# Final inverse-W row transform on the tensor engine: contraction split into 64-row halves, issued over pairs of row groups

A Trainium2 kernel in raw Bass, reviewed for correctness before it was run.

## The reference

~~~python
import numpy as np
import jax
import jax.numpy as jnp
def _softmax(x, axis=-1):
    return jax.nn.softmax(x, axis=axis)
def _gelu(x):
    return jax.nn.gelu(x, approximate=True)
def _silu(x):
    return jax.nn.silu(x)
def _sigmoid(x):
    return jax.nn.sigmoid(x)
def _layernorm(x, axis=-1, eps=1e-5):
    m = jnp.mean(x, axis=axis, keepdims=True)
    v = jnp.var(x, axis=axis, keepdims=True)
    return (x - m) / jnp.sqrt(v + eps)
def _scatter_add(tgt, idx, src, axis=0):
    return tgt.at[idx].add(src)
def _segment_sum(src, seg, n):
    return jax.ops.segment_sum(src, seg, n)
kernel_name = 'mk_conv_seq_d1_conv_nhwc768_a81cee'
def setup_inputs(seed: int = 0):
    np.random.seed(seed)
    _w = jnp.asarray
    def _rec_inputs():
        import jax
        import jax.numpy as jnp
        _gk = jax.random.key(seed)
        x = -4.65e-05 + 0.9999 * jax.random.normal(jax.random.fold_in(_gk, 1), (4, 128, 128, 768), jnp.float32)
        return x
    x = _rec_inputs()
    def _L0_conv_setup():
        import jax, jax.numpy as jnp
        import numpy as np
        B, H, W, C = (4, 128, 128, 768)
        NUM_BLOCKS = 8
        BLOCK = C // NUM_BLOCKS
        HSF = 1
        SCALE = 0.02
        LAMBD = 0.01
        HARD_FRAC = 1.0
        def softshrink(v, lambd):
            return jnp.where(v > lambd, v - lambd, jnp.where(v < -lambd, v + lambd, 0.0))
        key = jax.random.key(seed)
        ks = jax.random.split(key, 5)
        return {'x': jax.random.normal(ks[0], (B, H, W, C), dtype=jnp.float32), 'w1': SCALE * jax.random.normal(ks[1], (2, NUM_BLOCKS, BLOCK, BLOCK * HSF), dtype=jnp.float32), 'b1': SCALE * jax.random.normal(ks[2], (2, NUM_BLOCKS, BLOCK * HSF), dtype=jnp.float32), 'w2': SCALE * jax.random.normal(ks[3], (2, NUM_BLOCKS, BLOCK * HSF, BLOCK), dtype=jnp.float32), 'b2': SCALE * jax.random.normal(ks[4], (2, NUM_BLOCKS, BLOCK), dtype=jnp.float32)}
    _L0_conv_all = _L0_conv_setup()
    _L0_conv_in = {k: v for k, v in _L0_conv_all.items() if k in ('w1', 'b1', 'w2', 'b2', )}
    del _L0_conv_all
    return {
        "x": x,
        "L0_conv_w1": _L0_conv_in["w1"],
        "L0_conv_b1": _L0_conv_in["b1"],
        "L0_conv_w2": _L0_conv_in["w2"],
        "L0_conv_b2": _L0_conv_in["b2"],
    }
def reference(x, L0_conv_w1, L0_conv_b1, L0_conv_w2, L0_conv_b2):
    import jax
    import jax.numpy as jnp
    def _L0_conv_ref(x, w1, b1, w2, b2):
        import jax, jax.numpy as jnp
        import numpy as np
        B, H, W, C = (4, 128, 128, 768)
        NUM_BLOCKS = 8
        BLOCK = C // NUM_BLOCKS
        HSF = 1
        SCALE = 0.02
        LAMBD = 0.01
        HARD_FRAC = 1.0
        def softshrink(v, lambd):
            return jnp.where(v > lambd, v - lambd, jnp.where(v < -lambd, v + lambd, 0.0))
        bias = x
        dtype = x.dtype
        xf = jnp.fft.rfft2(x.astype(jnp.float32), axes=(1, 2), norm='ortho')
        b, h, wf, c = xf.shape
        xf = xf.reshape(b, h, wf, NUM_BLOCKS, BLOCK)
        total_modes = H * W // 2 + 1
        kept = min(int(total_modes * HARD_FRAC), wf)
        xr = jnp.real(xf[:, :, :kept])
        xi = jnp.imag(xf[:, :, :kept])
        o1r = jax.nn.relu(jnp.einsum('bhwni,nio->bhwno', xr, w1[0]) - jnp.einsum('bhwni,nio->bhwno', xi, w1[1]) + b1[0])
        o1i = jax.nn.relu(jnp.einsum('bhwni,nio->bhwno', xi, w1[0]) + jnp.einsum('bhwni,nio->bhwno', xr, w1[1]) + b1[1])
        o2r = jnp.einsum('bhwno,noi->bhwni', o1r, w2[0]) - jnp.einsum('bhwno,noi->bhwni', o1i, w2[1]) + b2[0]
        o2i = jnp.einsum('bhwno,noi->bhwni', o1i, w2[0]) + jnp.einsum('bhwno,noi->bhwni', o1r, w2[1]) + b2[1]
        o2r = softshrink(o2r, LAMBD)
        o2i = softshrink(o2i, LAMBD)
        if kept < wf:
            pad = [(0, 0), (0, 0), (0, wf - kept), (0, 0), (0, 0)]
            o2r = jnp.pad(o2r, pad)
            o2i = jnp.pad(o2i, pad)
        xc = (o2r + 1j * o2i).reshape(b, h, wf, c)
        out = jnp.fft.irfft2(xc, s=(H, W), axes=(1, 2), norm='ortho').astype(dtype)
        return out + bias
    def _gn(v, G=32, eps=1e-5):
        B_, H_, W_, C_ = v.shape
        g = v.reshape(B_, H_, W_, G, C_ // G)
        m = jnp.mean(g, axis=(1, 2, 4), keepdims=True)
        s = jnp.var(g, axis=(1, 2, 4), keepdims=True)
        return ((g - m) / jnp.sqrt(s + eps)).reshape(v.shape)
    def _ln_c(v, eps=1e-6):
        m = jnp.mean(v, axis=-1, keepdims=True)
        s = jnp.var(v, axis=-1, keepdims=True)
        return (v - m) / jnp.sqrt(s + eps)
    def _ln_t(v, eps=1e-5):
        m = jnp.mean(v, axis=-1, keepdims=True)
        s = jnp.var(v, axis=-1, keepdims=True)
        return (v - m) / jnp.sqrt(s + eps)
    def _to_tokens(v):
        B_, H_, W_, C_ = v.shape
        return v.reshape(B_, H_ * W_, C_)
    def _from_tokens(t, like):
        return t.reshape(like.shape)
    x = _L0_conv_ref(x, L0_conv_w1, L0_conv_b1, L0_conv_w2, L0_conv_b2)
    return x
_drawn_inputs = setup_inputs
def setup_inputs(seed=0):
    import zlib
    import numpy as np
    out = dict(_drawn_inputs(seed))
    spreads = {}
    factors = {'L0_conv_b1': 8.0}
    for name, (base, spread) in spreads.items():
        noise = np.random.default_rng([zlib.crc32(name.encode()), seed]).standard_normal(out[name].shape)
        drawn = base * np.exp(spread * noise) if base else spread * noise
        out[name] = jnp.asarray(drawn.astype(out[name].dtype))
    for name, factor in factors.items():
        out[name] = (out[name] * factor).astype(out[name].dtype)
    return out
~~~

## The kernel before

This version passed the check below.

~~~python
from contextlib import ExitStack
import concourse.bass as bass
from concourse import mybir
ACT = mybir.ActivationFunctionType
ALU = mybir.AluOpType
F32 = mybir.dt.float32
F32R = mybir.dt.float32r
B, H, W, C = 4, 128, 128, 768
NB = 8
CB = C // NB
LAMBD = 0.01
HC = H // 2 + 1
HS = H // 2 - 1
KW = W // 2 + 1
PAIRS = 2
STEPS = B * NB // PAIRS
CG = 4
LINE_SIZES = [CG] * 22 + [3, 2, 2, 1]
LINE_GROUPS = [(sum(LINE_SIZES[:i]), n) for i, n in enumerate(LINE_SIZES)]
NG = len(LINE_GROUPS)
assert sum(LINE_SIZES) == CB and NG % 2 == 0
KU = 3
NU = 1 + (KW - 2) // KU
HG = 5
NF = HC // HG
STORE_AFTER = (1, 3, 5, 7, 9, 11, 12)
LOADS = 4
STORES = 2 * len(STORE_AFTER)
WEIGHT_DMAS = 6
LAG1, LAG2 = 2, 3
WHOLE = (0, 1)
SPLIT = [v for v in range(NU) if v not in WHOLE]
DVE_SPLITS = (2,)
POOL_SPLITS = [v for v in SPLIT if v not in DVE_SPLITS]
SUM_LAST = 0
LOW_BANKS = (NU - 3, NU - 1)
COLS = {}
_at = 0
for _name, _n in (("fwd_w", W), ("fwd_h", 2 * HC), ("inv_h", H), ("inv_w_even", W), ("inv_w_odd", W),
                  ("merge_even", H), ("merge_odd", H)):
    COLS[_name] = (_at, _at + _n)
    _at += _n
TABLE = _at
def transform_table():
    import numpy as np
    def cos(a, b):
        k = np.outer(a, b) % 128
        v = np.cos(2 * np.pi * k / 128)
        v[(k == 32) | (k == 96)] = 0.0
        return v
    def sin(a, b):
        return cos(a, b) * 0 + np.where(np.outer(a, b) % 64 == 0, 0.0, np.sin(2 * np.pi * (np.outer(a, b) % 128) / 128))
    n = np.arange(128)
    kw = np.arange(1, 64)
    kh = np.concatenate([np.arange(0, 65), -np.arange(1, 64)])
    fwd_w = np.zeros((128, 128))
    fwd_w[:, 0] = 1.0
    fwd_w[:, 1] = 1.0 - 2.0 * (n % 2)
    fwd_w[:, 2::2] = cos(n, kw)
    fwd_w[:, 3::2] = -sin(n, kw)
    half = np.arange(0, 65)
    fwd_h = np.concatenate([cos(n, half), sin(n, half)], 1)
    inv_h = np.concatenate([cos(kh, half), sin(kh, kw)], 1)
    inv_even = np.zeros((128, 128))
    inv_even[0] = 1.0
    inv_even[1] = 1.0 - 2.0 * (n % 2)
    inv_even[2::2] = 2.0 * cos(kw, n)
    inv_even[3::2] = -2.0 * sin(kw, n)
    inv_odd = np.zeros((128, 128))
    inv_odd[0] = -1.0
    inv_odd[1] = -(1.0 - 2.0 * (n % 2))
    inv_odd[2::2] = -2.0 * sin(kw, n)
    inv_odd[3::2] = -2.0 * cos(kw, n)
    flip = (kh[:, None] == -kh[None, :]) | ((kh[:, None] + kh[None, :]) == 128)
    eye = np.eye(128)
    merge_even = (eye + flip) / 2
    merge_odd = (eye - flip) / 2
    return np.concatenate([fwd_w / 128, fwd_h, inv_h, inv_even / 128, inv_odd / 128,
                           merge_even, merge_odd], 1).astype(np.float32)
def build(nc, x, w1, b1, w2, b2, table, out):
    with ExitStack() as ctx:
        def sb(name, shape, dt=F32):
            return ctx.enter_context(nc.sbuf_tensor(name, shape, dt))
        def sem(name):
            return ctx.enter_context(nc.semaphore(name))
        tab = sb("tab", [128, TABLE])
        xs = [sb(f"x{p}", [W, H, CB]) for p in range(PAIRS)]
        ydg = sb("ydg", [128, 128, CB])
        w1i = sb("w1i", [CB, CB])
        w1g = sb("w1g", [CB, 3, CB])
        w1hi = sb("w1hi", [CB, 3, CB], F32R)
        w1lo = sb("w1lo", [CB, 3, CB], F32R)
        b1s = sb("b1s", [CB, 2])
        w2r = sb("w2r", [CB + 1, 2, CB])
        w2i = sb("w2i", [CB, 2, CB])
        pcopy = [sb(f"pcopy{j}", [CB, KU, 2 * HC]) for j in range(2)]
        z = [sb(f"z{j}", [CB, 3, KU, H]) for j in range(2)]
        zhi = [sb(f"zhi{j}", [CB, 3, KU, H], F32R) for j in range(2)]
        zlo = [sb(f"zlo{j}", [CB, 3, KU, H], F32R) for j in range(2)]
        tcopy = [sb(f"tcopy{j}", [CB, KU * H]) for j in range(2)]
        hid = [sb(f"hid{j}", [CB + 1, 2, KU * H]) for j in range(2)]
        clamped = [sb(f"clamped{j}", [128, KU, 2 * CB]) for j in range(2)]
        edge = sb("edge", [128, 2, 2, CB])
        vcopy = [sb(f"vcopy{j}", [W, HG, CB]) for j in range(3)]
        ps = ctx.enter_context(nc.psum_tensor("ps", [128, 8, 512], F32))
        fwd_w_loaded = sem("fwd_w_loaded")
        table_loaded = sem("table_loaded")
        ones_set = sem("ones_set")
        x_loaded = [sem(f"x_loaded{p}") for p in range(PAIRS)]
        stored = [sem(f"stored{p}") for p in range(PAIRS)]
        weights_loaded = sem("weights_loaded")
        w1g_ready = sem("w1g_ready")
        w1hi_ready = sem("w1hi_ready")
        w1lo_ready = sem("w1lo_ready")
        line_done = sem("line_done")
        line_act = sem("line_act")
        line_dve = sem("line_dve")
        p_done = sem("p_done")
        q_done = sem("q_done")
        p_copied = sem("p_copied")
        z_ready = sem("z_ready")
        zsum_ready = sem("zsum_ready")
        zhi_ready = sem("zhi_ready")
        zsum_hi_ready = sem("zsum_hi_ready")
        zlo_ready = sem("zlo_ready")
        zlo_dve_ready = sem("zlo_dve_ready")
        zsum_lo_ready = sem("zsum_lo_ready")
        t_done = sem("t_done")
        r_done = sem("r_done")
        mix1_done = sem("mix1_done")
        t_copied = sem("t_copied")
        mixed_ready = sem("mixed_ready")
        hid_ready = sem("hid_ready")
        mix2_done = sem("mix2_done")
        clamp_done = sem("clamp_done")
        shrunk = sem("shrunk")
        merge_done = sem("merge_done")
        merged = sem("merged")
        u_done = sem("u_done")
        v_done = sem("v_done")
        v_copied = sem("v_copied")
        plus_ready = sem("plus_ready")
        minus_ready = sem("minus_ready")
        y_ready = sem("y_ready")
        def mat(name):
            a, b = COLS[name]
            return tab[:, a:b]
        T_BANK, R_BANK, I_BANK, M_BANK = 2, 3, 4, 5
        E_BANK = T_BANK
        M_STEP = 320
        def p_bank(v):
            return {0: M_BANK, 2: M_BANK + 1}.get(v, 0)
        def q_bank(v):
            return 7 if v % 2 else 1
        def mixed2(v, a, b):
            bank = 0 if v in LOW_BANKS else M_BANK
            return ps[:, bank:bank + 2, :].rearrange("p b n -> p (b n)")[:, 0:KU * M_STEP].rearrange(
                "p (k n) -> p k n", k=KU)[:, a:b, 0:2 * CB]
        def split_count(q, v):
            return len(SPLIT) * q + SPLIT.index(v) + 1
        def wait_zlo(engine, q, v):
            if v in DVE_SPLITS:
                engine.wait_ge(zlo_dve_ready, len(DVE_SPLITS) * q + DVE_SPLITS.index(v) + 1)
            else:
                engine.wait_ge(zlo_ready, len(POOL_SPLITS) * q + POOL_SPLITS.index(v) + 1)
        def count(v):
            return KU if v else 2
        def kws(v):
            return 2 + KU * (v - 1) if v else 0
        def line_bank(stage, g):
            return (g + 2) % 8 if stage == 0 else g % 8
        def line_moves(stage, g):
            c, n = LINE_GROUPS[g]
            return ydg[:, :, c:c + n], ps[:, line_bank(stage, g), 0:n * 128].rearrange("p (c k) -> p k c", c=n)
        def odd_rows(g):
            return max(HG * g, 1), min(HG * g + HG, H // 2)
        def mirror(t, a, b):
            return t[:, H - a:H - b:-1, :]
        with nc.Block() as block:
            @block.sync
            def _(sp):
                sp.dma_start(tab[:, 0:W], table[:, 0:W]).then_inc(fwd_w_loaded, 16)
                def load_x(n, b, p):
                    src = x[bass.ds(b, 1), :, :, bass.ds(n * CB, CB)].rearrange("o h w c -> (o w) h c")
                    for i in range(LOADS):
                        rows = slice(i * H // LOADS, (i + 1) * H // LOADS)
                        sp.dma_start(xs[p][:, rows, :], src[:, rows, :]).then_inc(x_loaded[p], 16)
                def load_weights(n):
                    one = bass.ds(n, 1)
                    sp.dma_start(w1g[:, 0, :], w1[0:1, one].rearrange("r o i j -> (r o i) j")).then_inc(weights_loaded, 16)
                    sp.dma_start(w1i[:], w1[1:2, one].rearrange("r o i j -> (r o i) j")).then_inc(weights_loaded, 16)
                    sp.dma_start(b1s[:], b1[:, one].rearrange("r o (i z) -> (o i) r z", z=1)).then_inc(weights_loaded, 16)
                    sp.dma_start(w2r[0:CB], w2[:, one].rearrange("r o i j -> (o i) r j")).then_inc(weights_loaded, 16)
                    sp.dma_start(w2r[CB:CB + 1], b2[:, one].rearrange("r o j -> o r j")).then_inc(weights_loaded, 16)
                    sp.dma_start(w2i[:, 1, :], w2[0:1, one].rearrange("r o i j -> (r o i) j")).then_inc(weights_loaded, 16)
                with nc.allow_non_contiguous_dma(reason="biases, one element per partition"):
                    load_x(0, 0, 0)
                    sp.dma_start(tab[:, W:TABLE], table[:, W:TABLE]).then_inc(table_loaded, 16)
                    load_weights(0)
                    load_x(0, 1, 1)
                    def step(t, last):
                        for p in range(PAIRS):
                            q = t * PAIRS + p
                            if p == PAIRS - 1 and not last:
                                sp.wait_ge(mix2_done, KW * q + KW)
                                load_weights((q + 1) // B)
                            b = q % B
                            dst = out[bass.ds(b, 1), :, :, bass.ds(q // B * CB, CB)].rearrange("o h w c -> (o w) h c")
                            a = 0
                            for g in STORE_AFTER:
                                e = HG * (g + 1)
                                sp.wait_ge(y_ready, NF * q + NF + g + 1)
                                sp.dma_start(dst[:, a:e, :], xs[p][:, a:e, :]).then_inc(stored[p], 16)
                                lo, hi = H - min(e, H // 2) + 1, H - max(a, 1) + 1
                                sp.dma_start(dst[:, lo:hi, :], xs[p][:, lo:hi, :]).then_inc(stored[p], 16)
                                a = e
                            sp.wait_ge(stored[p], (t + 1) * 16 * STORES)
                            if not last:
                                load_x((q + PAIRS) // B, (q + PAIRS) % B, p)
                    with sp.Fori(0, STEPS - 1) as t:
                        step(t, False)
                    step(STEPS - 1, True)
            @block.tensor
            def _(pe):
                def lines(q, p, stage):
                    src = xs[p] if stage == 0 else ydg
                    rhs = mat("fwd_w") if stage == 0 else mat("inv_h")
                    for g in range(NG):
                        bank = line_bank(stage, g)
                        if g >= 8:
                            freed = line_dve if g % 2 else line_act
                            pe.wait_ge(freed, NG * q + stage * (NG // 2) + (g - 8) // 2 + 1)
                        elif stage == 0 and g % 2 == 0:
                            pe.wait_ge(y_ready, NF * q + NF - 4 + g // 2 + 1)
                        c, size = LINE_GROUPS[g]
                        for j in range(size):
                            mm = pe.matmul(ps[:, bank, j * 128:(j + 1) * 128], src[:, :, c + j], rhs,
                                           start=True, stop=True)
                        mm.then_inc(line_done, 1)
                def lines_moved(q, stage):
                    n = NG * q + (stage + 1) * (NG // 2)
                    pe.wait_ge(line_act, n)
                    pe.wait_ge(line_dve, n)
                def fwd_h(q, v):
                    for part in range(2 if v else 1):
                        if part == 0 and v >= 3:
                            pe.wait_ge(p_copied, (NU - 1) * q + v - 1)
                        if part == 1 and v >= 3:
                            pe.wait_ge(z_ready, NU * q + v - 1)
                        bank = (p_bank, q_bank)[part](v)
                        for k in range(count(v)):
                            idx = 2 * (kws(v) + k - 1) + part if v else k
                            mm = pe.matmul(ps[0:CB, bank, k * 2 * HC:(k + 1) * 2 * HC], ydg[:, idx, :], mat("fwd_h"),
                                           start=True, stop=True)
                        mm.then_inc((p_done, q_done)[part], 1)
                def mix1(q, v):
                    if v:
                        pe.wait_ge(mixed_ready, 2 * (NU * q + v))
                    def product(j, bank):
                        o = ps[0:CB, bank, 0:count(v) * H]
                        if v in WHOLE:
                            return pe.matmul(o, w1g[:, j, :], z[v % 2][:, j, 0:count(v), :], start=True, stop=True)
                        hi, lo = zhi[v % 2][:, j, 0:count(v), :], zlo[v % 2][:, j, 0:count(v), :]
                        pe.matmul(o, w1lo[:, j, :], hi, start=True, stop=False)
                        pe.matmul(o, w1hi[:, j, :], lo, start=False, stop=False)
                        return pe.matmul(o, w1hi[:, j, :], hi, start=False, stop=True)
                    def wait_sum():
                        if v in WHOLE:
                            pe.wait_ge(zsum_ready, NU * q + v + 1)
                        else:
                            pe.wait_ge(zsum_lo_ready, split_count(q, v))
                    if v != SUM_LAST:
                        wait_sum()
                        product(0, T_BANK).then_inc(t_done, 1)
                    if v in WHOLE:
                        pe.wait_ge(z_ready, NU * q + v + 1)
                    else:
                        wait_zlo(pe, q, v)
                    product(1, R_BANK).then_inc(r_done, 1)
                    last = product(2, I_BANK)
                    if v == SUM_LAST:
                        wait_sum()
                        last = product(0, T_BANK)
                    last.then_inc(mix1_done, 1)
                def mix2(q, v):
                    pe.wait_ge(hid_ready, NU * q + v + 1)
                    if v == LOW_BANKS[0]:
                        pe.wait_ge(p_copied, (NU - 1) * (q + 1))
                    elif v:
                        pe.wait_ge(shrunk, NU * q + (v - 1 if v > LOW_BANKS[0] else v))
                    for k in range(count(v)):
                        o = mixed2(v, k, k + 1)[:, 0, :]
                        pe.matmul(o, hid[v % 2][:, 0, k * H:(k + 1) * H], w2r[:].rearrange("p r c -> p (r c)"),
                                  start=True, stop=False)
                        pe.matmul(o, hid[v % 2][0:CB, 1, k * H:(k + 1) * H], w2i[:].rearrange("p r c -> p (r c)"),
                                  start=False, stop=True).then_inc(mix2_done, 1)
                def merge(q):
                    pe.wait_ge(shrunk, NU * q + 1)
                    o = ps[:, E_BANK, 0:2 * CB].rearrange("p (k c) -> p k c", k=2)
                    pe.matmul(o, mat("merge_even"), edge[:, :, 0, :], start=True, stop=False)
                    pe.matmul(o, mat("merge_odd"), edge[:, :, 1, :], start=False, stop=True).then_inc(merge_done, 1)
                def rows(q, g):
                    bank = 2 * (g % 4)
                    if g >= 4:
                        pe.wait_ge(y_ready, NF * q + NF + g - 3)
                    a, b = odd_rows(g)
                    pe.matmul(ps[:, bank + 1, 0:(b - a) * CB], mat("inv_w_odd"),
                              ydg[:, HC + a - 1:HC + b - 1, :].rearrange("p h c -> p (h c)"),
                              start=True, stop=True).then_inc(v_done, 1)
                    pe.matmul(ps[:, bank, 0:HG * CB], mat("inv_w_even"),
                              ydg[:, HG * g:HG * g + HG, :].rearrange("p h c -> p (h c)"),
                              start=True, stop=True).then_inc(u_done, 1)
                pe.wait_ge(fwd_w_loaded, 16)
                pe.wait_ge(ones_set, 2)
                with pe.Fori(0, STEPS) as t:
                    for p in range(PAIRS):
                        q = t * PAIRS + p
                        pe.wait_ge(x_loaded[p], (t + 1) * 16 * LOADS)
                        lines(q, p, 0)
                        pe.wait_ge(table_loaded, 16)
                        lines_moved(q, 0)
                        for v in range(NU + LAG2):
                            if v < NU:
                                fwd_h(q, v)
                            if LAG1 < v < NU + LAG1:
                                mix1(q, v - LAG1)
                            if v == LAG1 - 1:
                                if p == 0:
                                    pe.wait_ge(w1hi_ready, t + 1)
                                    pe.wait_ge(w1lo_ready, t + 1)
                                mix1(q, 0)
                            if v >= LAG2:
                                mix2(q, v - LAG2)
                        merge(q)
                        pe.wait_ge(shrunk, NU * q + NU)
                        pe.wait_ge(merged, q + 1)
                        lines(q, p, 1)
                        lines_moved(q, 1)
                        for g in range(NF):
                            rows(q, g)
            @block.scalar
            def _(act):
                def lines(q, stage):
                    for g in range(0, NG, 2):
                        act.wait_ge(line_done, 2 * NG * q + stage * NG + g + 1)
                        act.copy(*line_moves(stage, g)).then_inc(line_act, 1)
                def copy_p(q, v):
                    act.wait_ge(p_done, NU * q + v + 1)
                    if v >= 3:
                        act.wait_ge(z_ready, NU * q + v - 1)
                    act.copy(pcopy[v % 2][:].rearrange("p k n -> p (k n)"),
                             ps[0:CB, p_bank(v), 0:KU * 2 * HC]).then_inc(p_copied, 1)
                def split_high(q, v):
                    act.wait_ge(z_ready, NU * q + v + 1)
                    if v - 2 in SPLIT:
                        act.wait_ge(mix1_done, NU * q + v - 1)
                    k = count(v)
                    act.copy(zhi[v % 2][:, 1:3, 0:k, :], z[v % 2][:, 1:3, 0:k, :]).then_inc(zhi_ready, 1)
                def split_sum_high(q, v):
                    act.wait_ge(zsum_ready, NU * q + v + 1)
                    k = count(v)
                    act.copy(zhi[v % 2][:, 0, 0:k, :], z[v % 2][:, 0, 0:k, :]).then_inc(zsum_hi_ready, 1)
                def copy_t(q, u):
                    if u == SUM_LAST:
                        act.wait_ge(mix1_done, NU * q + u + 1)
                    else:
                        act.wait_ge(t_done, (NU - 1) * q + u)
                    if u >= 2:
                        act.wait_ge(mixed_ready, 2 * (NU * q + u - 1))
                    n = count(u) * H
                    act.copy(tcopy[u % 2][:, 0:n], ps[0:CB, T_BANK, 0:n]).then_inc(t_copied, 1)
                def relu(q, u):
                    for i in range(2):
                        act.wait_ge(mixed_ready, 2 * (NU * q + u) + i + 1)
                        h = hid[u % 2][0:CB, i, 0:count(u) * H]
                        ins = act.activation(h, h, ACT.Relu, bias=b1s[:, i:i + 1])
                    ins.then_inc(hid_ready, 1)
                act.wait_ge(ones_set, 2)
                with act.Fori(0, STEPS) as t:
                    for p in range(PAIRS):
                        q = t * PAIRS + p
                        lines(q, 0)
                        if p == 0:
                            act.wait_ge(weights_loaded, (t + 1) * 16 * WEIGHT_DMAS)
                            act.mul(w2i[:, 0, :], w2r[0:CB, 1, :], -1.0)
                            act.wait_ge(w1g_ready, t + 1)
                            act.copy(w1hi[:], w1g[:]).then_inc(w1hi_ready, 1)
                        copy_p(q, 1)
                        copy_t(q, 0)
                        copy_p(q, 2)
                        relu(q, 0)
                        copy_p(q, 3)
                        split_high(q, 2)
                        split_sum_high(q, 2)
                        copy_t(q, 1)
                        split_high(q, 3)
                        split_sum_high(q, 3)
                        relu(q, 1)
                        for v in range(4, NU + LAG1):
                            if v < NU:
                                copy_p(q, v)
                            copy_t(q, v - LAG1)
                            if v < NU:
                                split_high(q, v)
                                split_sum_high(q, v)
                            relu(q, v - LAG1)
                        act.wait_ge(merge_done, q + 1)
                        act.copy(ydg[:, 0:2, :].rearrange("p k c -> p (k c)"),
                                 ps[:, E_BANK, 0:2 * CB]).then_inc(merged, 1)
                        lines(q, 1)
                        for g in range(NF):
                            act.wait_ge(v_done, NF * q + g + 1)
                            if g >= 3:
                                act.wait_ge(y_ready, NF * q + NF + g - 2)
                            a, b = odd_rows(g)
                            act.copy(vcopy[g % 3][:, 0:b - a, :].rearrange("p h c -> p (h c)"),
                                     ps[:, 2 * (g % 4) + 1, 0:(b - a) * CB]).then_inc(v_copied, 1)
            @block.vector
            def _(dve):
                def lines(q, stage):
                    for g in range(1, NG, 2):
                        dve.wait_ge(line_done, 2 * NG * q + stage * NG + g + 1)
                        dve.tensor_copy(*line_moves(stage, g)).then_inc(line_dve, 1)
                def modes(q, v):
                    zr, zi = z[v % 2][:, 2], z[v % 2][:, 1]
                    if v >= 2:
                        if v - 2 in WHOLE:
                            dve.wait_ge(mix1_done, NU * q + v - 1)
                        else:
                            wait_zlo(dve, q, v - 2)
                            dve.wait_ge(zsum_lo_ready, split_count(q, v - 2))
                    if v == 0:
                        dve.wait_ge(p_done, NU * q + 1)
                        pp = ps[0:CB, p_bank(0), 0:2 * 2 * HC].rearrange("p (k n) -> p k n", k=2)
                        dve.tensor_copy(zr[:, 0:2, 0:HC], pp[:, :, 0:HC])
                        dve.tensor_copy(zr[:, 0:2, HC:H], pp[:, :, 1:HC - 1])
                        dve.tensor_scalar(zi[:, 0:2, 0:HC], pp[:, :, HC:2 * HC], -1.0, None, ALU.mult)
                        dve.tensor_copy(zi[:, 0:2, HC:H], pp[:, :, HC + 1:2 * HC - 1]).then_inc(z_ready, 1)
                        return
                    pc = pcopy[v % 2]
                    pq = ps[0:CB, q_bank(v), 0:KU * 2 * HC].rearrange("p (k n) -> p k n", k=KU)
                    dve.wait_ge(p_copied, (NU - 1) * q + v)
                    dve.wait_ge(q_done, (NU - 1) * q + v)
                    dve.tensor_tensor(zr[:, :, 0:HC], pq[:, :, HC:2 * HC], pc[:, :, 0:HC], ALU.add)
                    dve.tensor_tensor(zr[:, :, HC:H], pc[:, :, 1:HC - 1], pq[:, :, HC + 1:2 * HC - 1], ALU.subtract)
                    dve.tensor_tensor(zi[:, :, 0:HC], pq[:, :, 0:HC], pc[:, :, HC:2 * HC], ALU.subtract)
                    dve.tensor_tensor(zi[:, :, HC:H], pq[:, :, 1:HC - 1], pc[:, :, HC + 1:2 * HC - 1],
                                      ALU.add).then_inc(z_ready, 1)
                def split_low(q, v):
                    dve.wait_ge(zhi_ready, split_count(q, v))
                    dve.wait_ge(z_ready, NU * q + v + 1)
                    k = count(v)
                    dve.tensor_tensor(zlo[v % 2][:, 1:3, 0:k, :], z[v % 2][:, 1:3, 0:k, :],
                                      zhi[v % 2][:, 1:3, 0:k, :], ALU.subtract).then_inc(zlo_dve_ready, 1)
                def combine(q, v):
                    if v >= 2:
                        dve.wait_ge(mix2_done, KW * q + kws(v - 1))
                    n = count(v) * H
                    t = tcopy[v % 2][:, 0:n]
                    dve.wait_ge(t_copied, NU * q + v + 1)
                    dve.wait_ge(r_done, NU * q + v + 1)
                    dve.tensor_tensor(hid[v % 2][0:CB, 0, 0:n], t, ps[0:CB, R_BANK, 0:n],
                                      ALU.subtract).then_inc(mixed_ready, 1)
                    dve.wait_ge(mix1_done, NU * q + v + 1)
                    dve.tensor_tensor(hid[v % 2][0:CB, 1, 0:n], t, ps[0:CB, I_BANK, 0:n],
                                      ALU.add).then_inc(mixed_ready, 1)
                def shrink(q, v):
                    if v >= 2:
                        dve.wait_ge(shrunk, NU * q + v - 1)
                    pieces = [(0, 2), (2, 3)] if v == NU - 1 else [(0, count(v))]
                    for j, (a, b) in enumerate(pieces):
                        d, c = mixed2(v, a, b), clamped[v % 2][:, a:b, :]
                        if v:
                            lo = 2 * (kws(v) - 1)
                            dst = ydg[:, lo + 2 * a:lo + 2 * b, :].rearrange("p (k r) c -> p k (r c)", r=2)
                        else:
                            dst = edge[:].rearrange("p k r c -> p k (r c)")
                        dve.wait_ge(mix2_done, KW * q + kws(v) + b)
                        dve.tensor_scalar(c, d, LAMBD, -LAMBD, ALU.min, ALU.max).then_inc(clamp_done, 1)
                        dve.wait_ge(clamp_done, (NU + 1) * q + v + j + 1)
                        ins = dve.tensor_tensor(dst, d, c, ALU.subtract)
                    ins.then_inc(shrunk, 1)
                def finish(q, p, g):
                    a, b = odd_rows(g)
                    xm = mirror(xs[p], a, b)
                    u = ps[:, 2 * (g % 4), 0:HG * CB].rearrange("p (h c) -> p h c", c=CB)
                    dve.wait_ge(v_copied, NF * q + g + 1)
                    dve.tensor_tensor(xm, xm, vcopy[g % 3][:, 0:b - a, :], ALU.subtract).then_inc(minus_ready, 1)
                    xp = xs[p][:, HG * g:HG * g + HG, :]
                    dve.wait_ge(u_done, NF * q + g + 1)
                    dve.wait_ge(plus_ready, NF * q + g + 1)
                    dve.tensor_tensor(xp, u, xp, ALU.add)
                    dve.wait_ge(minus_ready, NF * q + g + 1)
                    dve.tensor_tensor(xm, u[:, a - HG * g:b - HG * g, :], xm, ALU.add).then_inc(y_ready, 1)
                dve.memset(hid[0][CB:CB + 1, 0, :], 1.0).then_inc(ones_set, 1)
                dve.memset(hid[1][CB:CB + 1, 0, :], 1.0).then_inc(ones_set, 1)
                dve.memset(clamped[0][0:1, 0, 0:1], 0.0).then_inc(y_ready, NF)
                dve.wait_ge(y_ready, NF)
                with dve.Fori(0, STEPS) as t:
                    for p in range(PAIRS):
                        q = t * PAIRS + p
                        lines(q, 0)
                        modes(q, 0)
                        modes(q, 1)
                        combine(q, 0)
                        modes(q, 2)
                        split_low(q, 2)
                        for v in range(LAG2, NU + LAG2):
                            if v < NU:
                                modes(q, v)
                            if v < NU + LAG1:
                                combine(q, v - LAG1)
                            shrink(q, v - LAG2)
                        lines(q, 1)
                        for g in range(NF):
                            finish(q, p, g)
            @block.gpsimd
            def _(pool):
                with pool.Fori(0, STEPS) as t:
                    pool.wait_ge(weights_loaded, (t + 1) * 16 * WEIGHT_DMAS)
                    pool.tensor_tensor(w1g[:, 1, :], w1g[:, 0, :], w1i[:], ALU.add)
                    pool.tensor_tensor(w1g[:, 2, :], w1i[:], w1g[:, 0, :], ALU.subtract).then_inc(w1g_ready, 1)
                    pool.wait_ge(w1hi_ready, t + 1)
                    pool.tensor_tensor(w1lo[:], w1g[:], w1hi[:], ALU.subtract).then_inc(w1lo_ready, 1)
                    for p in range(PAIRS):
                        q = t * PAIRS + p
                        for v in range(NU):
                            n = count(v)
                            zz, hi, lo = (t[v % 2] for t in (z, zhi, zlo))
                            pool.wait_ge(z_ready, NU * q + v + 1)
                            pool.tensor_tensor(zz[:, 0, 0:n, :], zz[:, 2, 0:n, :], zz[:, 1, 0:n, :],
                                               ALU.add).then_inc(zsum_ready, 1)
                            if v in WHOLE:
                                continue
                            if v - 2 in SPLIT:
                                pool.wait_ge(mix1_done, NU * q + v - 1)
                            if v not in DVE_SPLITS:
                                pool.wait_ge(zhi_ready, split_count(q, v))
                                pool.tensor_tensor(lo[:, 1:3, 0:n, :], zz[:, 1:3, 0:n, :], hi[:, 1:3, 0:n, :],
                                                   ALU.subtract).then_inc(zlo_ready, 1)
                            pool.wait_ge(zsum_hi_ready, split_count(q, v))
                            pool.tensor_tensor(lo[:, 0, 0:n, :], zz[:, 0, 0:n, :], hi[:, 0, 0:n, :],
                                               ALU.subtract).then_inc(zsum_lo_ready, 1)
                        for g in range(NF):
                            a, b = odd_rows(g)
                            xp = xs[p][:, a:b, :]
                            pool.wait_ge(v_copied, NF * q + g + 1)
                            pool.tensor_tensor(xp, xp, vcopy[g % 3][:, 0:b - a, :], ALU.add).then_inc(plus_ready, 1)
def kernel(x, L0_conv_w1, L0_conv_b1, L0_conv_w2, L0_conv_b2):
    import numpy as np
    import concourse.bacc as bacc
    from concourse.bass_utils import run_bass_kernel_spmd
    nc = bacc.Bacc("TRN2", target_bir_lowering=False, num_devices=1)
    arrays = {"x": x, "w1": L0_conv_w1, "b1": L0_conv_b1, "w2": L0_conv_w2, "b2": L0_conv_b2,
              "table": transform_table()}
    arrays = {name: np.ascontiguousarray(a) for name, a in arrays.items()}
    args = [nc.dram_tensor(f"in_{name}", a.shape, mybir.dt.from_np(a.dtype), kind="ExternalInput").ap()
            for name, a in arrays.items()]
    out = nc.dram_tensor("out", (B, H, W, C), F32, kind="ExternalOutput").ap()
    build(nc, *args, out)
    r = run_bass_kernel_spmd(nc, [{f"in_{name}": a for name, a in arrays.items()}], core_ids=[0])
    return r.results[0]["out"]
~~~

## The change

The last transform contracted all 128 mode rows in one fp32 matmul per output. Here each product is cut into a top and a low half of the contraction, so the odd product's top half and the even product's low half occupy different row groups of the array and can overlap. The second halves swap row groups and accumulate into the same banks. Row groups are processed in pairs, and a new semaphore `half_done` keeps a second half from starting before the first half of the same bank has finished.

~~~diff
--- before.py
+++ after.py
@@ -137,8 +137,9 @@
         merge_done = sem("merge_done")
         merged = sem("merged")
         u_done = sem("u_done")
         v_done = sem("v_done")
+        half_done = sem("half_done")
         v_copied = sem("v_copied")
         plus_ready = sem("plus_ready")
         minus_ready = sem("minus_ready")
         y_ready = sem("y_ready")
@@ -298,19 +299,28 @@
                     pe.wait_ge(shrunk, NU * q + 1)
                     o = ps[:, E_BANK, 0:2 * CB].rearrange("p (k c) -> p k c", k=2)
                     pe.matmul(o, mat("merge_even"), edge[:, :, 0, :], start=True, stop=False)
                     pe.matmul(o, mat("merge_odd"), edge[:, :, 1, :], start=False, stop=True).then_inc(merge_done, 1)
-                def rows(q, g):
+                def row_operands(g):
                     bank = 2 * (g % 4)
+                    a, b = odd_rows(g)
+                    v = ps[:, bank + 1, 0:(b - a) * CB]
+                    u = ps[:, bank, 0:HG * CB]
+                    odd = ydg[:, HC + a - 1:HC + b - 1, :].rearrange("p h c -> p (h c)")
+                    even = ydg[:, HG * g:HG * g + HG, :].rearrange("p h c -> p (h c)")
+                    return v, u, odd, even
+                TOP, LOW = slice(0, 64), slice(64, 128)
+                def first_halves(q, g):
                     if g >= 4:
                         pe.wait_ge(y_ready, NF * q + NF + g - 3)
-                    a, b = odd_rows(g)
-                    pe.matmul(ps[:, bank + 1, 0:(b - a) * CB], mat("inv_w_odd"),
-                              ydg[:, HC + a - 1:HC + b - 1, :].rearrange("p h c -> p (h c)"),
-                              start=True, stop=True).then_inc(v_done, 1)
-                    pe.matmul(ps[:, bank, 0:HG * CB], mat("inv_w_even"),
-                              ydg[:, HG * g:HG * g + HG, :].rearrange("p h c -> p (h c)"),
-                              start=True, stop=True).then_inc(u_done, 1)
+                    v, u, odd, even = row_operands(g)
+                    pe.matmul(v, mat("inv_w_odd")[TOP], odd[TOP], start=True, stop=False).then_inc(half_done, 1)
+                    pe.matmul(u, mat("inv_w_even")[LOW], even[LOW], start=True, stop=False).then_inc(half_done, 1)
+                def second_halves(q, g):
+                    v, u, odd, even = row_operands(g)
+                    pe.wait_ge(half_done, 2 * (NF * q + g + 1))
+                    pe.matmul(v, mat("inv_w_odd")[LOW], odd[LOW], start=False, stop=True).then_inc(v_done, 1)
+                    pe.matmul(u, mat("inv_w_even")[TOP], even[TOP], start=False, stop=True).then_inc(u_done, 1)
                 pe.wait_ge(fwd_w_loaded, 16)
                 pe.wait_ge(ones_set, 2)
                 with pe.Fori(0, STEPS) as t:
                     for p in range(PAIRS):
@@ -335,10 +345,15 @@
                         pe.wait_ge(shrunk, NU * q + NU)
                         pe.wait_ge(merged, q + 1)
                         lines(q, p, 1)
                         lines_moved(q, 1)
-                        for g in range(NF):
-                            rows(q, g)
+                        for g in range(0, NF, 2):
+                            first_halves(q, g)
+                            if g + 1 < NF:
+                                first_halves(q, g + 1)
+                            second_halves(q, g)
+                            if g + 1 < NF:
+                                second_halves(q, g + 1)
             @block.scalar
             def _(act):
                 def lines(q, stage):
                     for g in range(0, NG, 2):
~~~

## The check

The check is the build for the chip, then a run in the instruction-level simulator with its race detector on. The run must end, and the outputs must be finite and agree with the reference within bounds. The ways it can end:

A. it passes
B. a data race: two accesses to the same memory (SBUF, PSUM or DRAM) that nothing orders, a PSUM bank conflict among them
C. a semaphore race: a wait that different increments can meet, or an increment or clear that is not ordered with a wait and can change what the wait sees
D. deadlock or hang: instructions wait on each other for ever, whether the build finds the cycle, the simulator stops, or the run times out
E. NaN or inf turns up in an output or on the way
F. wrong values: finite, but they differ from the reference by more than the check allows
G. a read of memory that was never written or still holds another tile's data, or an access out of bounds
H. the build refuses the kernel: no space, an operand or instruction that the hardware rules do not allow, or a check of the builder such as low-precision accumulation
I. the chip stops the program with an error

## The review, before the run

The change touches only the PE block and one new semaphore. The consumers on ScalarE, VectorE and GpSimd keep their waits on `v_done`, `u_done`, `v_copied` and `y_ready`.

**Two halves into one bank (highest risk).** The odd product writes bank `2*(g%4)+1` from array rows 0–63, then again from rows 64–127. The PSUM page says that two TensorE writes from different row tiles into one bank and quadrant collide unless software separates them. Program order alone would therefore be weak, and `pe.wait_ge(half_done, 2 * (NF * q + g + 1))` supplies the separation.

Counts: each `first_halves` adds 2, which is 26 per unit `q` (NF = 13). Before unit `q` the count is 26q. After `first_halves(g)` it is 26q + 2(g+1), exactly the wait value. It reaches 832 over 32 units and is never cleared, like the other counters.

**The doubtful place.** In a pair, `first_halves(q, g + 1)` is issued before the wait for `g`. Four increments can then be outstanding when the wait needs the first two, and they alternate between the two row groups. If row groups could finish out of order, the two increments from g+1's and g's low-row matmuls could meet the wait while `v(g)` was still running.

The TensorE page states that matmuls start and complete in program order, including across row tiles. The first two increments are then those of `g`. The kernel already relies on ordered PE increments: `line_done` is waited on at intermediate counts while later lines are in flight. This closes the suspicion unless the race detector treats row groups as separate streams. It deserves the least trust.

**Other overlaps inside a pair.** The matmuls allowed to overlap write banks 2(g%4), 2(g%4)+1, 2((g+1)%4) and 2((g+1)%4)+1, all distinct. No `start=True` clears the written-bits of another open group, because each group has its own bank.

**Bank reuse.** For g ≥ 4, `first_halves` waits for `NF*q + NF + g - 3`, which means `finish(g-4)` is done. That finish waited for `v_copied` and `u_done`, so both banks have been written and read. For g < 4, `lines_moved(q, 1)` has drained all eight banks. The next unit's lines start at bank 2 after `finish(9)`, then take banks 4, 6 and 0 after `finish(10)` to `finish(12)`. That is unchanged and still right.

**Deadlock.** Hoisting `first_halves(g+1)` before `second_halves(g)` adds a wait on `finish(g-3)`. For g = 4 that is `finish(1)`, whose second halves belong to pair (0,1). For g = 6 it is `finish(3)`, from pair (2,3). No wait needs a matmul behind it. g = 12 runs alone because both `if g + 1 < NF` guards skip 13.

**Consumer signals.** `v_done` and `u_done` fire once per group, on the `stop=True` half, so all downstream counts stay at 13 per unit. The stopping half starts only after the `half_done` wait, so its increment implies the whole sum.

**ydg overwrite.** The next unit's line copies write `ydg` after `line_done`. Those line matmuls use all 128 rows and follow the last halves in PE order, so the old reads are finished.

**Shapes and operands.** `[TOP]` and `[LOW]` slice the partition dimension of a 2-D access pattern. Partial indexing already appears in `w1[0:1, one]`. Stationary and moving operands both start at 0 or both at 64, with 64 partitions, a legal row position. Widths are 384 (g = 0 and 12, odd) or 480, within one bank. Everything is fp32.

**Numerics.** `inv[0:64].T @ y[0:64] + inv[64:128].T @ y[64:128]` is the former product. Each output gets top plus low exactly once, odd in the order top–low and even low–top. Only fp32 rounding order differs. Each bank begins with `start=True`, so nothing stale or unwritten enters.

**Build.** One more semaphore is within the 256 on the core, of which some are reserved. The wait expression has the same form as the existing `2 * (NU * q + v)`.

Chances: A 70%, B 10%, C 8%, D 2%, E 1%, F 3%, G 1%, H 4%, I 1%.

Forecast: A.

## The result

The version passed the check. It also gave the right result on a Trainium2 chip.

## An earlier try

An earlier version of this change failed with a data race:

~~~text
PsumBankConflict: PSUM bank conflict (core 0): PE WRITE(ps) and the earlier PE WRITE(ps) both use PSUM bank 1, partitions 0-31, and nothing orders them: the earlier instruction is PE instruction #639 and engine PE is only synchronized with PE instructions through #638. PSUM collision: two Tensor Engine matmuls from different row tiles (stationary operands at SBUF partitions 0 and 64, tiling mode 64x128) write the same PSUM bank quadrant (partitions 0-127 and 0-127) without ordering. The PE array runs different row tiles of one tiling mode concurrently; on trn2 this is NRT error 1004 (PSUM_COLLISION) at 4 or more fp32 columns per matmul and silently wrong sums at 1-2 columns. Order the two with a semaphore wait, or put them on different banks. (neuron-cc's scheduler fences such pairs, in a pass concourse does not run; Tile serializes the accesses to each PSUM bank.)
Prior Instruction I-1532 :  PE Matmult wait:S[line_dve]>=R[PE_tmp_1528] out=[dt.float32@ps_set+512:[[4096, 128], [1, 384]]] in=[dt.float32@ydg_set+6240:[[12288, 64], [1, 384]], dt.float32@tab_set+514:[[898, 64], [1, 128]]] start_tensor_calc=True stop_tensor_calc=False tile_size=(64, 128) tile_position=(0, 0) 
[cut]
~~~

From that version to this one:

~~~diff
--- before.py
+++ after.py
@@ -138,6 +138,7 @@
         merged = sem("merged")
         u_done = sem("u_done")
         v_done = sem("v_done")
+        half_done = sem("half_done")
         v_copied = sem("v_copied")
         plus_ready = sem("plus_ready")
         minus_ready = sem("minus_ready")
@@ -299,20 +300,26 @@
                     o = ps[:, E_BANK, 0:2 * CB].rearrange("p (k c) -> p k c", k=2)
                     pe.matmul(o, mat("merge_even"), edge[:, :, 0, :], start=True, stop=False)
                     pe.matmul(o, mat("merge_odd"), edge[:, :, 1, :], start=False, stop=True).then_inc(merge_done, 1)
-                def rows(q, g):
+                def row_operands(g):
                     bank = 2 * (g % 4)
-                    if g >= 4:
-                        pe.wait_ge(y_ready, NF * q + NF + g - 3)
                     a, b = odd_rows(g)
                     v = ps[:, bank + 1, 0:(b - a) * CB]
                     u = ps[:, bank, 0:HG * CB]
                     odd = ydg[:, HC + a - 1:HC + b - 1, :].rearrange("p h c -> p (h c)")
                     even = ydg[:, HG * g:HG * g + HG, :].rearrange("p h c -> p (h c)")
-                    top, low = slice(0, 64), slice(64, 128)
-                    pe.matmul(v, mat("inv_w_odd")[top], odd[top], start=True, stop=False)
-                    pe.matmul(u, mat("inv_w_even")[low], even[low], start=True, stop=False)
-                    pe.matmul(v, mat("inv_w_odd")[low], odd[low], start=False, stop=True).then_inc(v_done, 1)
-                    pe.matmul(u, mat("inv_w_even")[top], even[top], start=False, stop=True).then_inc(u_done, 1)
+                    return v, u, odd, even
+                TOP, LOW = slice(0, 64), slice(64, 128)
+                def first_halves(q, g):
+                    if g >= 4:
+                        pe.wait_ge(y_ready, NF * q + NF + g - 3)
+                    v, u, odd, even = row_operands(g)
+                    pe.matmul(v, mat("inv_w_odd")[TOP], odd[TOP], start=True, stop=False).then_inc(half_done, 1)
+                    pe.matmul(u, mat("inv_w_even")[LOW], even[LOW], start=True, stop=False).then_inc(half_done, 1)
+                def second_halves(q, g):
+                    v, u, odd, even = row_operands(g)
+                    pe.wait_ge(half_done, 2 * (NF * q + g + 1))
+                    pe.matmul(v, mat("inv_w_odd")[LOW], odd[LOW], start=False, stop=True).then_inc(v_done, 1)
+                    pe.matmul(u, mat("inv_w_even")[TOP], even[TOP], start=False, stop=True).then_inc(u_done, 1)
                 pe.wait_ge(fwd_w_loaded, 16)
                 pe.wait_ge(ones_set, 2)
                 with pe.Fori(0, STEPS) as t:
@@ -339,8 +346,13 @@
                         pe.wait_ge(merged, q + 1)
                         lines(q, p, 1)
                         lines_moved(q, 1)
-                        for g in range(NF):
-                            rows(q, g)
+                        for g in range(0, NF, 2):
+                            first_halves(q, g)
+                            if g + 1 < NF:
+                                first_halves(q, g + 1)
+                            second_halves(q, g)
+                            if g + 1 < NF:
+                                second_halves(q, g + 1)
             @block.scalar
             def _(act):
                 def lines(q, stage):
~~~

## Why

**Two halves in one bank.** The riskiest place is the odd and the even product, each now two matmuls from different row groups into one PSUM bank. The earlier try shows that program order does not cover this. It issued the same four matmuls with no wait between first and second halves and failed: "two Tensor Engine matmuls from different row tiles (stationary operands at SBUF partitions 0 and 64, tiling mode 64x128) write the same PSUM bank quadrant".

The prior instruction in that message is the odd top half of g = 0. Its `ydg` offset 6240 is 65 · 96, which is `HC + a - 1` with a = 1. Its table offset 514 is the start of `inv_w_odd`, and bank 1 is `bank + 1` for g = 0. The message also gives the rule: PE "is only synchronized with PE instructions through #638", and the earlier write is #639.

The passing version adds the missing edge. Both first halves carry `.then_inc(half_done, 1)`, and `second_halves` begins with `pe.wait_ge(half_done, 2 * (NF * q + g + 1))`. Each group adds 2, so 26q + 2(g+1) increments exist once the first halves of group g are done. A threshold smaller by 2 would be met by the previous group's first halves and would leave the pair of group g unordered again (not run).

**Four increments outstanding.** In a pair, `first_halves(q, g + 1)` stands before the wait for g, so two later increments could in principle help to meet it. The Trainium skill ("TensorE: Matmul & The Clock Gate") says that matmuls start and complete in program order, row tiles included. The first two increments are therefore those of group g. The detector accepted the wait with this layout.

**Bank reuse.** The two groups of a pair use four distinct banks. Group g ≥ 4 returns to the banks of g − 4 only after `pe.wait_ge(y_ready, NF * q + NF + g - 3)`, that is, after `finish(g-4)`. That finish waited for `v_copied` and `u_done`, which follow the `stop=True` halves. An increment of `v_done` left on the first half would have let ScalarE copy half a sum (not run).

**No deadlock from hoisting.** From g = 4 on, `first_halves(q, g + 1)` waits for `finish(g-3)`, whose second halves stand in an earlier pair in PE code order. Hoisting four groups ahead would break this. The first halves of g + 4 would wait for `finish(g)`, while the second halves of g stood behind that wait on the same engine (not run).

**Sums.** Each bank holds one accumulation group at a time, opened by `start=True` and continued by `start=False` over the same columns and partitions. No other group's `start=True` falls into that bank before it is read. Top and low rows each enter each output once.

**What is not settled.** The fix changed two things, the wait and the pairing, and no run printed here has only one of them. That the wait is the decisive one follows from the message and the code. The even product had the same shape of conflict in the earlier try, but the printed part of the message, which is cut, names only the odd one. No timing is printed, so nothing shows whether the halves really overlapped or saved time.

## On a chip

A simulator pass leaves open whether the real array keeps the two row tiles of a bank apart at every timing; the Trainium skill ("PSUM — Partial Sum Buffer") reports error 1004 or silently wrong sums when it does not. Here the version also gave the right result on a Trainium2 chip, which agrees with the ordering argument but does not by itself prove it for every timing.

## The review in hindsight

The forecast was right. The deciding step was the first one. It took the two halves of a bank as a collision unless software separates them, said that "Program order alone would therefore be weak", and then counted `half_done`: 26 per unit, with the wait at 26q + 2(g+1). The earlier try confirms this, since the same matmuls without the wait were reported as a bank conflict.

The review also named the place it trusted least, the four outstanding increments in a pair. It closed that with in-order completion, with the reservation "unless the race detector treats row groups as separate streams". The earlier message shows that the detector does not take program order as ordering two row tiles on one bank. It still accepted the increments of completed matmuls as ordering them, so the reservation did not bite.

## What to carry to other kernels

When a matmul's contraction is split over row groups that accumulate into one PSUM bank, look for a semaphore wait between the halves; order on the same engine was not enough in the earlier try. Count the increments of the first halves against the wait over every trip, and keep the consumer's signal on the last half only. When first halves are hoisted for overlap, check that no bank-free wait among them depends on a second half that stands later on the same engine.
